# A change to a kernel

A Trainium2 kernel in raw Bass. Each change is traced through the code before it is run; then its result is given, and at the end why.

## The inputs

The reference program's inputs, by name, type and shape:

~~~text
x: float32 [8, 256, 256]
ctx_1024: float32 [8, 256, 256]
mask_BxS2_bf1: bool [8, 256]
L0_attn_w_cq: float32 [256, 96]
L0_attn_g_qnorm: float32 [96]
L0_attn_w_dq_nope: float32 [96, 512]
L0_attn_w_dq_rope: float32 [96, 1024]
L0_attn_w_ckv: float32 [256, 32]
L0_attn_g_kvnorm: float32 [32]
L0_attn_w_dk_nope: float32 [32, 512]
L0_attn_w_dv: float32 [32, 512]
L0_attn_w_krope: float32 [256, 64]
L0_attn_w_imp: float32 [256, 1]
L0_attn_w_selk: float32 [256, 1536]
L0_attn_w_selv: float32 [256, 512]
L0_attn_w_wink: float32 [256, 1536]
L0_attn_w_winv: float32 [256, 512]
L0_attn_w_gate: float32 [256, 3]
L0_attn_w_proj: float32 [512, 256]
L0_xattn_Wq: float32 [256, 256]
L0_xattn_bq: float32 [256]
L0_xattn_Wk: float32 [256, 256]
L0_xattn_bk: float32 [256]
L0_xattn_Wv: float32 [256, 256]
L0_xattn_bv: float32 [256]
L0_xattn_Wo: float32 [256, 256]
L0_xattn_bo: float32 [256]
L0_ffn_W1: float32 [8, 256, 1024]
L0_ffn_b1: float32 [8, 1024]
L0_ffn_W2: float32 [8, 1024, 256]
L0_ffn_b2: float32 [8, 256]
L0_ffn_Wr: float32 [256, 8]
L0_ffn_br: float32 [8]
~~~

## The kernel

This version passes the check below. Parts that the changes do not touch are left out, as marked.

~~~python
from contextlib import ExitStack
import numpy as np
import concourse.bass as bass
from concourse import mybir
F32 = mybir.dt.float32
F32R = mybir.dt.float32r
BF16 = mybir.dt.bfloat16
U8 = mybir.dt.uint8
ALU = mybir.AluOpType
ACT = mybir.ActivationFunctionType
AX = mybir.AxisListType.X
P = 128
NB, T, C = 8, 256, 256
NT = T // P
NC = C // P
NH = 16
HD = 32
QK = 3 * HD
HW = NH * HD
# ... lines 20 to 25 left out
NE, HID = 8, 1024
NTOK = NB * T
TILES = NTOK // P
NHT = HID // P
# ... lines 30 to 32 left out
CH = 512
NCH = NTOK // CH
# ... lines 35 to 52 left out
PR_SLOTS = 4
# ... lines 54 to 60 left out
    def __init__(self, sem, per, base=0):
        self.sem, self.per, self.base = sem, per, base
    def at(self, i, k):
        return i * self.per + (k + self.base)
class BankPlan:
    def __init__(self, full, free):
        self.full, self.free = full, free
        self.place, self.count, self.ahead = {}, {}, {}
    def add(self, name, bank, ahead=False):
        assert ahead or not self.ahead.get(bank), (name, bank)
        self.place[name] = (bank, self.count.get(bank, 0), ahead)
        self.count[bank] = self.count.get(bank, 0) + 1
        self.ahead[bank] = self.ahead.get(bank, 0) + ahead
    def bank(self, name):
        return self.place[name][0]
    def full_sem(self, name):
        return self.full[self.bank(name)]
    def free_sem(self, name):
        return self.free[self.bank(name)]
# ... lines 80 to 85 left out
    def turns(self, bank, i):
        return i * self.count[bank] + (self.ahead[bank] + PRIMED)
class Chain:
    def __init__(self, sem, per=0, i=0):
        self.sem, self.per, self.i, self.n = sem, per, i, 0
    def step(self):
        self.n += 1
        return self.sem
    def value(self):
        return self.i * self.per + self.n
# ... lines 96 to 106 left out
def block_plan(full, free):
    plan = BankPlan(full, free)
# ... lines 109 to 147 left out
def placed(nc, ctx, name, shape, dt=F32):
    gap = -(-(-nc.sbuf_base // 32) * 32) % LINE
    if gap:
        ctx.enter_context(nc.sbuf_tensor(f"{name}_gap", [P, gap // 4], F32))
    return ctx.enter_context(nc.sbuf_tensor(name, shape, dt))
class Shared:
    def __init__(self, nc, ctx):
        base = -(-nc.sbuf_base // 32) * 32
        ctx.enter_context(nc.sbuf_tensor("arena", [P, 30208], F32))
        def put(name, at, shape, dt=F32):
            return nc.alloc_sbuf_tensor_at(name, shape, dt, offset=base + at)
        self.w_qd = put("w_qd", 0, [P, 4, HW])
        self.w_kw = put("w_kw", 8192, [P, NC, 3, HW])
        self.w_ks = put("w_ks", 20480, [P, NC, 3, HW])
        self.w_vw = put("w_vw", 32768, [P, NC, HW])
        self.w_vs = put("w_vs", 36864, [P, NC, HW])
        self.x_hi = put("x_hi", 0, [P, NC, NTOK], F32R)
        self.x_lo = put("x_lo", 16384, [P, NC, NTOK], F32R)
        self.big = put("big", 32768, [P, 2, TILES * NE * NE])
        self.rot = put("rot", 40960, [P, 2, NH, P])
        self.qT = put("qT_sb", 57344, [P, NH, T])
        self.kT = put("kT_sb", 73728, [QK, NH, KEEP + T])
        self.v1 = put("v1_sb", 94208, [P, NT, HW])
        self.vw = put("vw_sb", 98304, [P, NT, HW])
        self.vs = put("vs_sb", 102400, [P, HW])
# ... lines 173 to 180 stand in the diff
        self.b1 = put("b1_sb", 102400, [P, NE, NHT])
        self.rt = put("route_t", 102656, [P, NE, TILES])
        self.lower8 = put("lower8", 103168, [P, NE, NE])
        self.st = put("st2", 103424, [P, TILES, 6])
        self.mv = put("mv2", 103808, [P, TILES, 2])
        self.ve = put("ve2", 103936, [P, TILES])
        self.rstd = put("rstd2", 104000, [P, TILES])
        self.half = put("half2", 104064, [P, TILES])
        self.x2 = put("x2", 104448, [P, TILES, C])
        def sb(name, shape, dt=F32):
            return placed(nc, ctx, name, shape, dt)
        self.ident = sb("ident", [P, P])
        self.r_raw = sb("r_raw", [P, NC, NE])
        self.r_hi = sb("r_hi", [P, NC, NE], F32R)
        self.r_lo = sb("r_lo", [P, NC, NE], F32R)
        self.b_r = sb("b_r", [P, NE])
class HandOver:
    def __init__(self, banks, rows_done, split_hi, split_lo):
        self.banks, self.rows_done, self.split_hi, self.split_lo = banks, rows_done, split_hi, split_lo
def attention_stage(nc, outer, block, sh, w):
    ctx = ExitStack()
    with ctx:
        def sb(name, shape, dt=F32):
            return placed(nc, ctx, name, shape, dt)
        def sem(name):
            return outer.enter_context(nc.semaphore(name))
        BANKS = ("S0", "S1", "S2", "S3", "T0", "T1", "O", "X")
        pst = {b: ctx.enter_context(nc.psum_tensor(f"ps_{b}", [P, 512], F32)) for b in BANKS}
        plan = block_plan({b: sem(f"full_{b}") for b in BANKS}, {b: sem(f"free_{b}") for b in BANKS})
        def ps(name):
            return pst[plan.bank(name)]
# ... lines 212 to 214 left out
        for name, bank in ((("x2T", 0, 0), "S2"), (("x2T", 0, 1), "S3"), (("x2T", 1, 0), "X"), (("x2T", 1, 1), "T1"),
                           (("x2T", 2, 0), "X"), (("x2T", 2, 1), "T1"), *((("route", j), "X") for j in range(EARLY))):
            late.add(name, bank)
# ... lines 218 to 229 left out
        w_qd, w_kw, w_vw, w_ks, w_vs = sh.w_qd, sh.w_kw, sh.w_vw, sh.w_ks, sh.w_vs
# ... lines 231 to 247 left out
        ident = sh.ident
# ... lines 249 to 277 left out
        rot, qT, kT, v1, vw, vs = sh.rot, sh.qT, sh.kT, sh.v1, sh.vw, sh.vs
# ... lines 279 to 301 left out
        def rot_part(k, n):
            if k < 3:
                at = NT * T + k * (HW // PR_SLOTS)
                part = pr[0:n, :, at:at + HW // PR_SLOTS]
                return part.rearrange("p a (h d) -> p a h d", d=HD)
# ... lines 307 to 376 left out
        def unit_part(u, c):
            kind, t = UNITS[u]
            return slice(0, P) if kind != "ks" else slice(KEEP, 2 * KEEP) if c == "b" else slice(0, KEEP)
# ... lines 380 to 382 left out
        def _(sp):
            n = 0
            def load(dst, src, signal):
                nonlocal n
                n += 1
                sp.dma_start(dst, src, allow_slow_non_contiguous=True).then_inc(signal, 16)
# ... lines 389 to 460 left out
            sp.dma_start(sh.w_raw[:, 0:2, :], w["W1"].rearrange("e (c p) h -> e p c h", p=P)[0]).then_inc(s_raw0, 16)
            sp.dma_start(sh.w_raw[:, 2:4, :].rearrange("p a (b d) -> p (a b) d", d=C),
                         w["W2"].rearrange("e (t p) d -> e p t d", p=P)[0]).then_inc(s_raw0, 16)
            sp.dma_start(sh.b1[:, :, :], w["b1"]).then_inc(s_raw0, 16)
            sp.wait_ge(s_raw0, 48)
        @block.gpsimd
        def _(pool):
# ... lines 468 to 474 left out
            pool.wait_ge(ch.sem, ch.value())
# ... lines 476 to 484 left out
            pool.wait_ge(ch.sem, ch.value())
# ... lines 486 to 491 left out
            def front(i):
# ... lines 493 to 496 left out
                def rope_sums(u):
# ... lines 498 to 508 left out
                    pool.tensor_tensor(x1_, r[0], r[2], ALU.subtract).then_inc(rope_out.sem, 1)
# ... lines 510 to 599 left out
        def _(act):
# ... lines 601 to 614 left out
            def front(i):
# ... lines 616 to 636 left out
                if i == 0:
                    act.wait_ge(s_absorb, 1)
                    act.copy(w_q[:, 3, :], pst["S0"][0:QL, :]).then_inc(s_absorbed, 1)
# ... lines 640 to 660 left out
                act.copy(xres[:, :, :], xin[:, :, :]).then_inc(xres_sb.sem, 1)
# ... lines 662 to 679 left out
            def heads_out(i, name, g):
                act.wait_ge(pv_done.sem, pv_done.at(i, NH + 8 * g + 8 if name == "ox" else 4 * g + 4))
                act.copy(oT[:, g, :], ps((name, g))[:, 0:T]).then_inc(plan.free_sem((name, g)), 1)
# ... lines 683 to 716 left out
            def cross(i, following):
# ... lines 718 to 744 left out
                def turn_probs_x(h):
# ... lines 746 to 751 left out
                    act.copy(pTx[:, h % PT_SLOTS, :], pst[turns.bank(f)][:, :]).then_inc(turns.free_sem(f), 1)
# ... lines 753 to 767 left out
            def split_high(piece):
                act.copy(sh.w_hi0[:, piece, :], sh.w_raw[:, piece, :]).then_inc(s_split0_hi, 1)
# ... lines 770 to 778 left out
            def expert_front():
                def high(j, c):
                    f = ("x2T", j, c)
                    act.wait_ge(late.full_sem(f), late.after(f, 0))
                    act.copy(sh.x_hi[:, c, CH * j:CH * j + CH], pst[late.bank(f)][:, :]).then_inc(s_hi, 1)
# ... lines 784 to 811 left out
        def _(dve):
            dve.memset(pst["T1"][:, :], 0.0).then_inc(s_wide, 1)
# ... lines 814 to 824 left out
            def split_router():
                dve.wait_ge(w_late_in, 16 * N_LATE)
                dve.tensor_copy(sh.r_hi[:, :, :], sh.r_raw[:, :, :]).then_inc(s_parity, 1)
# ... lines 828 to 830 left out
            def front(i):
                c = Chain(s_front, FRONT_STEPS, i)
                def rope_products(u, k):
# ... lines 834 to 839 left out
                    if u < 4:
                        src = split4(ps(f)[:, :])
                    else:
                        src = ps(f)[unit_part(u, "ab"[k]), :].rearrange("p (a h d) -> p a h d", a=PR_SLOTS, d=HD)
# ... lines 844 to 865 left out
                def own_scores():
# ... lines 867 to 871 left out
                    dve.wait_ge(c.sem, c.value())
# ... lines 873 to 878 left out
                dve.tensor_copy(xT[:, :, :], pst["O"][:, :].rearrange("p (c t) -> p c t", c=NC)).then_inc(xT_done.sem, 1)
# ... lines 880 to 885 left out
                for t in range(NT):
# ... lines 887 to 889 left out
                    dve.wait_ge(c.sem, c.value())
# ... lines 891 to 894 left out
                    dve.wait_ge(c.sem, c.value())
# ... lines 896 to 909 left out
                dve.wait_ge(c.sem, c.value())
# ... lines 911 to 916 left out
                dve.wait_ge(c.sem, c.value())
                dve.tensor_tensor(k1r[:, :, HD:2 * HD], ktmp[:, 0], ktmp[:, 2], ALU.subtract).then_inc(c.step(), 1)
# ... lines 919 to 925 left out
                dve.wait_ge(c.sem, c.value())
# ... lines 927 to 933 left out
                dve.wait_ge(c.sem, c.value())
# ... lines 935 to 948 left out
                dve.wait_ge(c.sem, c.value())
                dve.tensor_tensor(rank[:, :], above[:, :], level[:, :], ALU.add).then_inc(c.step(), 1)
                dve.wait_ge(c.sem, c.value())
# ... lines 952 to 963 left out
                dve.wait_ge(c.sem, c.value())
# ... lines 965 to 1037 left out
            def variance(c):
                dve.wait_ge(c.sem, c.value())
# ... lines 1040 to 1042 left out
                dve.wait_ge(c.sem, c.value())
# ... lines 1044 to 1052 left out
            def cross(i, following):
# ... lines 1054 to 1061 left out
                dve.tensor_scalar(fill, mrow[:, :], 1.0, -MASK_FILL / X_SCALE,
                                  ALU.subtract, ALU.mult).then_inc(c.step(), 1)
                dve.tensor_copy(mrowf[:, :], mrow[:, :]).then_inc(c.step(), 1)
                dve.wait_ge(c.sem, c.value())
# ... lines 1066 to 1092 left out
                def turn_probs_x(h):
# ... lines 1094 to 1099 left out
                    dve.tensor_copy(pTx[:, h % PT_SLOTS, :], pst[turns.bank(f)][:, :]).then_inc(turns.free_sem(f), 1)
# ... lines 1101 to 1161 left out
        def _(pe):
# ... lines 1163 to 1181 left out
            def product(i, name, m, n, lhs, rhs):
                pe.wait_ge(plan.free_sem(name), plan.before(name, i))
                ks = len(lhs)
                for k in range(ks):
                    last = mm(ps(name)[0:m, 0:n], lhs[k], rhs[k], k == 0, k == ks - 1)
                last.then_inc(plan.full_sem(name), 1)
# ... lines 1188 to 1337 left out
            def head_step(i, k):
# ... lines 1339 to 1349 left out
                def values(h0):
# ... lines 1351 to 1356 left out
                    if h0 % 4 + QUAD == 4 and plan.bank(("o", g)) == "X":
                        pe.sem_inc(plan.full_sem(("o", g)), 1)
                    for piece in range(6):
                        for h in heads_:
                            j = h % 4
                            o = ps(("o", g))[HD * j:HD * j + HD, 0:T]
                            col = slice(HD * h, HD * h + HD)
# ... lines 1364 to 1399 left out
            def cross(i, following):
# ... lines 1401 to 1407 left out
                def linear(name, src, wt):
                    pe.wait_ge(plan.free_sem(name), plan.before(name, i))
                    for t in range(NT):
                        for c in range(NC):
                            last = mm(ps(name)[:, T * t:T * t + C], src[:, c, P * t:P * t + P], wt[:, c, :],
                                      c == 0, c == NC - 1)
                    last.then_inc(plan.full_sem(name), 1)
                def turned_linear(name, src, wt):
                    pe.wait_ge(plan.free_sem(name), plan.before(name, i))
                    for b in range(NC):
                        for c in range(NC):
                            last = mm(ps(name)[:, T * b:T * b + T], wt[:, c, P * b:P * b + P], src[:, c, :],
# ... lines 1420 to 1435 left out
                def scores_x(h0):
# ... lines 1437 to 1441 left out
                    for q in range(NT):
                        for h in (h0, h0 + 1):
                            strip = slice(HD * (h % 4), HD * (h % 4) + HD)
                            turns, f, row_ = sx(i, h)
                            last = mm(pst[turns.bank(f)][:, T * q:T * q + T], qx[strip, a, b, P * q:P * q + P],
# ... lines 1447 to 1449 left out
                def turn_probs_x(h):
# ... lines 1451 to 1453 left out
                    for k in range(NT):
                        for q in range(NT):
                            last = pe.transpose(pst[turns.bank(f)][:, T * k + P * q:T * k + P * q + P],
# ... lines 1457 to 1503 left out
            def expert_front():
                def rows_turned(j, c):
                    f = ("x2T", j, c)
                    pe.wait_ge(late.free_sem(f), late.before(f, 0))
                    for k in range(CH // P):
                        last = pe.transpose(pst[late.bank(f)][:, P * k:P * k + P],
                                            sh.x2[:, CH // P * j + k, P * c:P * c + P], ident[:, :])
                    last.then_inc(late.full_sem(f), 1)
                def route_scores(j):
                    f = ("route", j)
                    tok = slice(CH * j, CH * j + CH)
                    terms = []
                    for c in range(NC):
                        hi, lo = sh.x_hi[:, c, tok], sh.x_lo[:, c, tok]
                        terms += [(sh.r_hi[:, c, :], hi), (sh.r_hi[:, c, :], lo), (sh.r_lo[:, c, :], hi)]
# ... lines 1519 to 1521 left out
                    for n, (a, b) in enumerate(terms):
                        last = mm(pst[late.bank(f)][0:NE, :], a, b, n == 0, n == len(terms) - 1)
# ... lines 1524 to 1556 left out
def expert_stage(nc, outer, block, sh, ends, w, shares, out):
    ctx = outer
    if True:
        def sb(name, shape, dt=F32):
            return placed(nc, ctx, name, shape, dt)
        def sem(name):
            return ctx.enter_context(nc.semaphore(name))
        BANKS = ("H0", "H1", "H2", "H3", "Y0", "Y1", "Y2", "Y3")
        pst = {b: ctx.enter_context(nc.psum_tensor(f"ps_{b}", [P, 512], F32)) for b in BANKS}
        TT = CH // P
        TILES2 = 2 * TT
        NQ = NHT // 2
        STEPS = 2 * NE
# ... lines 1570 to 1576 stand in the diff
        for c in range(NC):
            pre.add(("x2T", c), f"Y{c}")
        pre.add("scores", "Y2")
# ... lines 1580 to 1593 stand in the diff
        scaled = sb("scaled", [P, 2, CH])
        total = sb("total", [P, NC, NTOK])
        share = sh.share
        lower8, rt, half, st, mv, ve, rstd = sh.lower8, sh.rt, sh.half, sh.st, sh.mv, sh.ve, sh.rstd
        s_const = sem("consts2")
        s_hi = sem("x_hi_last")
        s_dve = sem("dve_chain2")
        s_exp = sem("route_exp")
        s_exp_in = sem("route_exp_in")
        s_rt = sem("route_done")
        s_b2 = sem("b2_in")
# ... lines 1605 to 1625 stand in the diff
            return 4 * min(g, QUADS - 2) + b + 1
        def slice_after(g):
# ... lines 1628 to 1634 stand in the diff
            return tensor[:, 0:2, :].rearrange("p c (m h) -> p (c m) h", m=2)
        w1_v = w["W1"].rearrange("e (c p) h -> e p c h", p=P)
        w2_v = w["W2"].rearrange("e (t p) d -> e p t d", p=P)
        def given_up(eng, bank):
            eng.wait_ge(*ends.banks[bank])
        @block.sync
        def _(sp):
            prime(sp, [*pre.full.values(), *pre.free.values()])
            def load(e):
                sp.dma_start(w_raw[:, 0:2, :], w1_v[e]).then_inc(raw_in, 16)
                sp.dma_start(w_raw[:, 2:4, :].rearrange("p a (b d) -> p (a b) d", d=C), w2_v[e]).then_inc(raw_in, 16)
            sp.wait_ge(ends.split_lo, 4)
            load(1)
            sp.dma_start(b2[:, :, :], w["b2"]).then_inc(s_b2, 16)
            def load_share(s):
                sp.dma_start(share[:, s % 2, :], shares[s // 2, 2 * CH * (s % 2):2 * CH * (s % 2) + 2 * CH].partition_broadcast(P)
# ... lines 1651 to 1656 left out
            for e in range(1, NE):
# ... lines 1658 to 1660 left out
                if e + 1 < NE:
                    sp.wait_ge(w_low, slices(e, NQ - 1))
# ... lines 1663 to 1672 left out
        def _(pool):
            c = Chain(s_const)
            pool.memset(lower8[:, :, :], 1.0).then_inc(c.step(), 1)
            pool.memset(half[:, :], -0.5).then_inc(c.step(), 1)
            pool.wait_ge(c.sem, c.value())
            pool.affine_select(out=lower8[:, :, :], in_=lower8[:, :, :], compare_op=ALU.is_gt, fill=0.0,
                               base=0, pattern=[[1, NE], [-1, NE]], channel_multiplier=0).then_inc(c.step(), 1)
            def rstds(j):
                tiles = slice(TT * j, TT * j + TT)
                pool.wait_ge(s_var, j + 1)
                pool.tensor_tensor(rstd[:, tiles], ve[:, tiles], half[:, tiles], ALU.pow).then_inc(s_rstd, 1)
            def low_slice(e, q):
                pool.wait_ge(w_high, slices(e, q))
# ... lines 1686 to 1693 stand in the diff
                for k in range(4):
                    pool.wait_ge(rect_sb, tiles_of(g, k + 1))
                    pool.tensor_tensor(h_lo[:, g % RING, k, :], h_sb[:, k, :], h_hi[:, g % RING, k, :].bitcast(F32),
                                       ALU.subtract).then_inc(low_sb, 1)
                if slice_after(g):
                    low_slice(*slice_after(g))
                if g >= QUADS - 2:
                    rstds(g - QUADS + 2)
            for tt in range(TILES2):
                t = TILES2 + tt
# ... lines 1704 to 1706 left out
        def _(act):
            def opening(g):
                if g == 1:
                    for c in range(NC):
                        f = ("x2T", c)
                        act.wait_ge(pre.full_sem(f), pre.after(f, 0))
                        act.copy(x_hi[:, c, CH * LAST_ROWS:NTOK], pst[pre.bank(f)][:, :]).then_inc(s_hi, 1)
                if g == 1:
                    act.wait_ge(pre.full_sem("scores"), pre.after("scores", 0))
                    act.copy(scT[:, CH * LAST_ROWS:NTOK], pst["Y2"][0:NE, :]).then_inc(pre.free_sem("scores"), 1)
                if g == 3:
                    act.wait_ge(s_exp_in, 1)
                    act.activation(small[:, 2, :], small[:, 1, :], ACT.Exp).then_inc(s_exp, 1)
                    act.wait_ge(rt_full, 1)
                    act.copy(rt_turned, pst["H3"][:, 0:P]).then_inc(rt_out, 1)
            def rectify(g, k, src):
                e, p, q = quad(g)
                bias = b1[:, e, q + NQ * (k // 2):q + NQ * (k // 2) + 1]
                if k == 0 and g >= RING:
# ... lines 1726 to 1746 stand in the diff
            def last_rows():
                for cc in range(NC):
                    f = ("x2T", cc)
                    dve.wait_ge(s_hi, cc + 1)
                    dve.tensor_tensor(x_lo[:, cc, CH * LAST_ROWS:NTOK], pst[pre.bank(f)][:, :],
                                      x_hi[:, cc, CH * LAST_ROWS:NTOK].bitcast(F32), ALU.subtract
                                      ).then_inc(pre.free_sem(f), 1)
            def sm(k):
                return small[:, k, :].rearrange("p (t e) -> p t e", e=NE)
            def pair(k, a):
                return sm(k)[:, :, :].unsqueeze(3 if a else 2).to_broadcast([P, TILES, NE, NE])
            def route():
                dve.wait_ge(pre.full_sem("route"), pre.after("route", 0))
                ins = dve.tensor_tensor(sm(0), pst["Y3"][:, 0:TILES * NE].rearrange("p (t e) -> p t e", e=NE),
                                        sh.b_r[:, :].unsqueeze(1).to_broadcast([P, TILES, NE]), ALU.add)
                ins.then_inc(pre.free_sem("route"), 1)
                dve.wait_ge(pre.free_sem("route"), pre.after("route", 0))
                v = [sh.big[:, k, :].rearrange("p (t e f) -> p t e f", e=NE, f=NE) for k in range(2)]
# ... lines 1765 to 1767 left out
                dve.wait_ge(c.sem, c.value())
                dve.tensor_tensor(v[1], v[1], lower8[:, :, :].unsqueeze(1).to_broadcast([P, TILES, NE, NE]),
                                  ALU.mult).then_inc(c.step(), 1)
                dve.wait_ge(c.sem, c.value())
                dve.tensor_tensor(v[0], v[0], v[1], ALU.add).then_inc(c.step(), 1)
                dve.wait_ge(c.sem, c.value())
                dve.tensor_reduce(small[:, 3, :], v[0].rearrange("p t e f -> p (t e) f"), AX, ALU.add).then_inc(c.step(), 1)
                dve.wait_ge(c.sem, c.value())
                dve.scalar_tensor_tensor(small[:, 4, :], small[:, 3, :], 2.0, small[:, 0, :],
                                         ALU.is_lt, ALU.mult).then_inc(c.step(), 1)
                dve.wait_ge(c.sem, c.value())
                dve.tensor_reduce(small[:, 5, 0:TILES], sm(4), AX, ALU.max).then_inc(c.step(), 1)
                dve.wait_ge(c.sem, c.value())
                dve.tensor_tensor(sm(1), sm(4), small[:, 5, 0:TILES].unsqueeze(2).to_broadcast([P, TILES, NE]),
                                  ALU.subtract).then_inc(s_exp_in, 1)
                dve.wait_ge(s_exp, 1)
                dve.tensor_reduce(small[:, 5, 0:TILES], sm(2), AX, ALU.add).then_inc(c.step(), 1)
                dve.wait_ge(c.sem, c.value())
                dve.reciprocal(small[:, 5, TILES:2 * TILES], small[:, 5, 0:TILES]).then_inc(c.step(), 1)
                dve.wait_ge(c.sem, c.value())
                dve.tensor_tensor(sm(0), sm(2),
                                  small[:, 5, TILES:2 * TILES].unsqueeze(2).to_broadcast([P, TILES, NE]),
                                  ALU.mult).then_inc(c.step(), 1)
                dve.wait_ge(c.sem, c.value())
                dve.tensor_copy(rt[:, :, :], small[:, 0, :].rearrange("p (t e) -> p e t", e=NE)
                                ).then_inc(s_rt, 1)
                dve.wait_ge(s_rt, 1)
            def variances(tiles):
                for t in tiles:
                    dve.bn_stats(st[:, t, :], x2[:, t, :]).then_inc(c.step(), 1)
                dve.wait_ge(c.sem, c.value())
                for t in tiles:
                    dve.bn_aggr(mv[:, t, :], st[:, t, :]).then_inc(c.step(), 1)
                dve.wait_ge(c.sem, c.value())
# ... lines 1802 to 1804 left out
            def normalise(tiles, turn_):
                dve.wait_ge(s_rstd, turn_ + 1)
                for t in tiles:
                    ins = dve.tensor_scalar(x2[:, t, :], x2[:, t, :], mv[:, t, 0:1], rstd[:, t:t + 1],
                                            ALU.subtract, ALU.mult)
                ins.then_inc(s_out_sb, 1)
            def output(s, b):
                e, n, o = s // 2, b // 2, b % 2
                at = 2 * CH * (s % 2) + CH * n
                to = total[:, o, at:at + CH] if e == 0 else scaled[:, o, :]
                dve.wait_ge(y_part, y_bank(NQ * s + NQ - 1, b))
                return dve.scalar_tensor_tensor(to, pst[f"Y{b}"][:, :], b2[:, e, o:o + 1],
                                                share[:, s % 2, CH * n:CH * n + CH], ALU.add, ALU.mult)
            def output_pair(s, n):
                e, at = s // 2, 2 * CH * (s % 2) + CH * n
# ... lines 1820 to 1823 left out
                for o in range(NC):
# ... lines 1825 to 1827 left out
                    else:
                        dve.tensor_tensor(total[:, o, at:at + CH], total[:, o, at:at + CH], scaled[:, o, :], ALU.add
# ... lines 1830 to 1833 left out
                else:
                    dve.wait_ge(total_done, 4 * s)
                dve.wait_ge(share_in[s % 2], 16 * (s // 2 + 1))
                output_pair(s, 0)
                output_pair(s, 1)
            def add_turned(group):
                dve.wait_ge(turn_full, group + 1)
                bank = turned_bank(group)
                for tt in range(2):
# ... lines 1843 to 1943 stand in the diff
                    add_turned(0)
                    add_turned(1)
                    dve.wait_ge(turn_read, 4)
                    variances(range(0, TT))
                if g == QUADS - 2:
                    add_turned(2)
                    add_turned(3)
                    dve.wait_ge(turn_read, TILES2)
                    variances(range(TT, TILES2))
# ... lines 1953 to 1956 left out
            dve.wait_ge(share_in[1], 16 * NE)
# ... lines 1958 to 1962 left out
            for t in range(TILES2, TILES2 + TT):
                dve.wait_ge(turn_read, t + 1)
                variances([t])
            output(last, 3).then_inc(y_read, 1)
            for o in range(NC):
                dve.wait_ge(y_read, 4 * last + 2 + o + 1)
                dve.tensor_tensor(total[:, o, NTOK - CH:NTOK], total[:, o, NTOK - CH:NTOK], scaled[:, o, :], ALU.add
# ... lines 1970 to 1974 left out
            for t in range(TILES2 + TT, TILES):
                dve.wait_ge(turn_read, t + 1)
# ... lines 1977 to 1981 left out
        def _(pe):
            def mm(out_, lhsT, rhs, start=True, stop=True):
                return pe.matmul(out_, lhsT, rhs, start=start, stop=stop)
# ... lines 1985 to 1987 left out
            def router():
                tok = slice(CH * LAST_ROWS, NTOK)
# ... lines 1990 to 1992 left out
                terms = [x for c in range(NC) for x in split_terms(
                    (sh.r_hi[:, c, :], x_hi[:, c, tok]), (sh.r_lo[:, c, :], x_lo[:, c, tok]))]
                for n, (a, b) in enumerate(terms):
                    last = mm(pst["Y2"][0:NE, :], a, b, n == 0, n == len(terms) - 1)
                last.then_inc(pre.full_sem("scores"), 1)
            def turned_scores():
                pe.wait_ge(pre.free_sem("scores"), pre.after("scores", 0))
                given_up(pe, "X")
                for t in range(TILES):
                    last = pe.transpose(pst["Y3"][:, NE * t:NE * t + NE], scT[:, P * t:P * t + P],
                                        ident[0:NE, 0:NE])
                last.then_inc(pre.full_sem("route"), 1)
            def last_rows():
                pe.wait_ge(*ends.rows_done)
                for c in range(NC):
# ... lines 2008 to 2010 left out
                    for k in range(TT):
                        last = pe.transpose(pst[pre.bank(f)][:, P * k:P * k + P],
                                            x2[:, TT * LAST_ROWS + k, P * c:P * c + P], ident[:, :])
                    last.then_inc(pre.full_sem(f), 1)
            def bank_given_back(bank):
                f = (("x2T", 0), ("x2T", 1), "scores", "route")[bank]
                pe.wait_ge(pre.free_sem(f), pre.after(f, 0))
            def passes(bank, pieces):
                terms = [x for hi, lo in pieces for x in split_terms(hi, lo)]
                for n, (a, b) in enumerate(terms):
                    last = mm(pst[f"H{bank}"][:, :], a, b, n == 0, n == len(terms) - 1)
                last.then_inc(full[bank], 1)
            def hidden_dense(g):
# ... lines 2024 to 2029 stand in the diff
                    if g == 0:
# ... lines 2031 to 2071 stand in the diff
                for g in gs:
                    e, p, q = quad(g)
                    col = slice(C * q + P * o, C * q + P * o + P)
                    for m in range(2):
                        terms += split_terms((w_hi[:, 2 + m, col], h_hi[:, g % RING, 2 * m + n, :]),
                                             (w_lo[:, 2 + m, col], h_lo[:, g % RING, 2 * m + n, :]))
                q0, q1 = quad(gs[0])[2], quad(gs[-1])[2]
                for k, (x, y) in enumerate(terms):
                    last = mm(pst[f"Y{b}"][:, :], x, y, q0 == 0 and k == 0, q1 == NQ - 1 and k == len(terms) - 1)
                last.then_inc(y_part, 1)
            def outputs(gs, banks=range(4)):
                s, q = gs[0] // NQ, gs[0] % NQ
                pe.wait_ge(low_sb, tiles_of(gs[-1], 4))
                if gs[0] == 0:
                    pe.wait_ge(ends.split_lo, 4)
# ... lines 2087 to 2092 left out
            def turned_shares():
                pe.wait_ge(s_rt, 1)
                pe.wait_ge(rect_sb, tiles_of(3, 4))
                pe.transpose(pst["H3"][:, 0:P], rt[:, :, :].rearrange("p e t -> p (e t)"), ident[:, :]).then_inc(rt_full, 1)
            def turn_total(group):
                for tt in range(2):
                    at = P * (2 * group + tt)
                    for o in range(NC):
                        last = pe.transpose(pst[turned_bank(group)][:, C * tt + P * o:C * tt + P * o + P],
                                            total[:, o, at:at + P], ident[:, :])
                last.then_inc(turn_full, 1)
            hidden_dense(0)
            hidden_dense(1)
            last_rows()
            hidden_dense(2)
            router()
            outputs([0], range(2))
            turned_scores()
            outputs([0], range(2, 4))
            outputs([1])
            for g in range(3, DENSE):
                hidden_dense(g)
                outputs([g - 1])
# ... lines 2116 to 2135 stand in the diff
            outputs(last, [3])
            pe.wait_ge(total_done, 4 * STEPS)
            for group in (6, 7):
                turn_total(group)
def build(nc, w, out):
    with ExitStack() as ctx:
        shared = Shared(nc, ctx)
        block = ctx.enter_context(nc.Block())
        ends = attention_stage(nc, ctx, block, shared, w)
        shares = nc.dram_tensor("shares", (NE, NTOK), F32).ap()
        expert_stage(nc, ctx, block, shared, ends, w, shares, out)
def _layouts(a):
    def heads(x, parts):
        return x.reshape(x.shape[0], NH, parts, HD).transpose(0, 2, 1, 3).reshape(x.shape[0], parts, HW)
    def strips(x, parts):
        return x.reshape(x.shape[0], NH, parts, HD)[:, STRIP_HEADS].transpose(0, 2, 1, 3).reshape(x.shape[0], parts, HW)
# ... lines 2152 to 2157 left out
    return {
# ... lines 2159 to 2173 left out
        "b1": g[ff + "b1"].reshape(NE, NHT, P).transpose(2, 0, 1), "b2": g[ff + "b2"].reshape(NE, NC, P).transpose(2, 0, 1),
# ... lines 2175 to 2188 left out
~~~

## The check

Each version is built for the chip and then run in the instruction-level simulator with its race detector on. The run must end, and the outputs must be finite and agree with the reference within bounds. A version can fail by a data race, a semaphore race, a deadlock, NaN or inf, wrong values, a read of memory that it has not written, or a refusal by the build. The simulator fills memory that was never written with NaN and refuses most reads of bytes that still belong to an earlier tile.

## Change 1, to the kernel above

~~~diff
--- before.py
+++ after.py
@@ -173,8 +173,6 @@
         self.w_raw = put("w_raw", 40960, [P, 4, 1024])
         self.w_hi0 = put("w_hi0", 57344, [P, 4, 1024], F32R)
         self.w_lo0 = put("w_lo0", 86016, [P, 4, 1024], F32R)
-        self.mix_hi = put("mix_hi", 73728, [P, 3, 512], F32R)
-        self.mix_lo = put("mix_lo", 79872, [P, 3, 512], F32R)
         self.turned = put("turned", 73728, [NE, NTOK])
         self.b2 = put("b2_sb", 104128, [P, NE, NC])
         self.share = put("share", 32768, [P, 2, 1024])
@@ -1570,7 +1568,7 @@
         QUADS = STEPS * NQ
         DENSE = 2 * NQ
         RING = 2
-        MIX = 3
+        PIECES = 2
         LAST_ROWS = NCH - 1
         PRE_BANKS = BANKS[4:]
         pre = BankPlan({b: sem(f"pre_full_{b}") for b in PRE_BANKS}, {b: sem(f"pre_free_{b}") for b in PRE_BANKS})
@@ -1580,14 +1578,11 @@
         pre.add("route", "Y3")
         x2, x_hi, x_lo, w_raw, ident = sh.x2, sh.x_hi, sh.x_lo, sh.w_raw, sh.ident
         scT, b1, b2 = sh.turned, sh.b1, sh.b2
-        w_hi, w_lo, mix_hi, mix_lo = sh.w_hi0, sh.w_lo0, sh.mix_hi, sh.mix_lo
+        w_hi, w_lo = sh.w_hi0, sh.w_lo0
         h_sb = sb("h_sb", [P, 4, CH])
         sb("half_line", [P, 8])
         h_hi = ctx.enter_context(nc.sbuf_tensor("h_hi", [P, RING, 4, CH], F32R))
         h_lo = ctx.enter_context(nc.sbuf_tensor("h_lo", [P, RING, 4, CH], F32R))
-        dif_hi = sb("dif_hi", [P, 2, 4, CH], F32R)
-        dif_lo = sb("dif_lo", [P, 2, 4, CH], F32R)
-        mix = sb("mix", [P, MIX, CH])
         part = sb("part", [P, 3, CH])
         small = part[:, 1:3, :].rearrange("p k n -> p (k n)")[:, 0:6 * TILES * NE].rearrange("p (k n) -> p k n", k=6)
         rt_turned = part[:, 0, 0:P]
@@ -1605,21 +1600,13 @@
         s_var, s_rstd, s_out_sb, s_out = sem("var2"), sem("rstd2_done"), sem("out_sb"), sem("out_dma")
         raw_in = sem("raw_in")
         w_high, w_low = sem("weights_high2"), sem("weights_low2")
-        dif_done = sem("differences_done")
         full = [sem(f"hidden_full_{b}") for b in "abcd"]
-        part_out, sum_out = sem("part_out"), sem("sum_out")
         rect_sb, low_sb = sem("rectified_sb"), sem("rectified_low")
         y_part, y_read, total_done = sem("y_part"), sem("y_read"), sem("total_done")
         rt_full, rt_out, s_kept, share_in = sem("rt_full"), sem("rt_out"), sem("shares_kept"), [sem(f"share_in_{n}") for n in range(2)]
         turn_full, turn_read = sem("total_turned"), sem("turned_read")
         def quad(g):
             return g // DENSE, g // NQ % 2, g % NQ
-        def twice(g, n):
-            return g + 1 if g < DENSE else DENSE + 2 * (g - DENSE) + n
-        def parts(g, n):
-            return 2 * (g - DENSE) + n
-        def sums_of(g, n):
-            return 7 * (g - DENSE) + n
         def tiles_of(g, n):
             return 4 * g + n
         def y_bank(g, b):
@@ -1628,7 +1615,7 @@
             e, q = (g - NQ - 2) // DENSE, (g - NQ - 2) % DENSE
             return (e + 1, q) if g >= NQ + 2 and q < NQ and e + 1 < NE else None
         def slices(e, q):
-            return (MIX * (NQ * (e - 1) + q + 1))
+            return PIECES * (NQ * (e - 1) + q + 1)
         def turned_bank(group):
             return ("H1", "H3", "H1", "H3", "H0", "H1", "H2", "H3")[group]
         def quarters(tensor):
@@ -1686,8 +1673,6 @@
                 cols, rows_ = slice(P * q, P * q + P), slice(C * q, C * q + C)
                 pool.tensor_tensor(quarters(w_lo)[:, :, cols], quarters(w_raw)[:, :, cols],
                                    quarters(w_hi)[:, :, cols].bitcast(F32), ALU.subtract).then_inc(w_low, 1)
-                pool.tensor_tensor(mix_lo[:, :, cols], mix[:, :, cols], mix_hi[:, :, cols].bitcast(F32),
-                                   ALU.subtract).then_inc(w_low, 1)
                 pool.tensor_tensor(w_lo[:, 2:4, rows_], w_raw[:, 2:4, rows_], w_hi[:, 2:4, rows_].bitcast(F32),
                                    ALU.subtract).then_inc(w_low, 1)
             for g in range(QUADS):
@@ -1726,21 +1711,13 @@
                     act.wait_ge(y_part, y_bank(g - RING, 3))
                 act.activation(h_hi[:, g % RING, k, :], src, ACT.Relu, bias=bias)
                 act.activation(h_sb[:, k, :], src, ACT.Relu, bias=bias).then_inc(rect_sb, 1)
-            for g in range(DENSE):
+            for g in range(QUADS):
                 for k in range(4):
                     act.wait_ge(full[k], g + 1)
                     if g:
                         act.wait_ge(low_sb, tiles_of(g - 1, k + 1))
                     rectify(g, k, pst[f"H{k}"][:, :])
                 opening(g)
-            for g in range(DENSE, QUADS):
-                act.wait_ge(full[0], twice(g, 1))
-                act.copy(part[:, 0, :], pst["H0"][:, :]).then_inc(part_out, 1)
-                act.wait_ge(full[2], twice(g, 1))
-                act.copy(part[:, 1, :], pst["H2"][:, :]).then_inc(part_out, 1)
-                for k in range(4):
-                    act.wait_ge(sum_out, sums_of(g, (1, 5, 6, 7)[k]))
-                    rectify(g, k, h_sb[:, k, :])
         @block.vector
         def _(dve):
             c = Chain(s_dve)
@@ -1843,101 +1820,20 @@
                     t = 2 * group + tt
                     dve.tensor_tensor(x2[:, t, :], pst[bank][:, C * tt:C * tt + C], x2[:, t, :], ALU.add
                                       ).then_inc(turn_read, 1)
-            def difference(out_, a, b, op=ALU.subtract):
-                return dve.tensor_tensor(out_, a, b, op).then_inc(c.step(), 1)
-            def ready():
-                dve.wait_ge(c.sem, c.value())
-            def differences(p, which):
-                xh, xl = x_hi[:, :, :].bitcast(F32), x_lo[:, :, :].bitcast(F32)
-                n1, n2 = (slice(2 * CH * p + CH * n, 2 * CH * p + CH * n + CH) for n in range(2))
-                d = [mix[:, n, :] for n in range(3)]
-                def split(n, src):
-                    ready()
-                    dve.tensor_copy(dif_hi[:, p, n, :], src).then_inc(c.step(), 1)
-                    ready()
-                    dve.tensor_tensor(dif_lo[:, p, n, :], src, dif_hi[:, p, n, :].bitcast(F32), ALU.subtract
-                                      ).then_inc(dif_done, 1)
-                if which == 0:
-                    difference(d[0], xh[:, 0, n2], xh[:, 0, n1])
-                    difference(d[1], xl[:, 0, n2], xl[:, 0, n1])
-                    ready()
-                    difference(d[0], d[0], d[1], ALU.add)
-                    split(0, d[0])
-                    difference(d[1], xh[:, 1, n2], d[0])
-                    ready()
-                    difference(d[1], d[1], xl[:, 1, n2], ALU.add)
-                    split(1, d[1])
-                else:
-                    difference(d[2], xh[:, 1, n1], d[1])
-                    ready()
-                    difference(d[2], d[2], xl[:, 1, n1], ALU.add)
-                    split(3, d[2])
-                    difference(d[0], xh[:, 1, n2], xh[:, 0, n2])
-                    difference(d[1], xl[:, 1, n2], xl[:, 0, n2])
-                    ready()
-                    difference(d[0], d[0], d[1], ALU.add)
-                    split(2, d[0])
-                    dve.wait_ge(dif_done, 4 * p + 4)
-            def mixed_weights(e):
+            def high_slice(e, q):
                 dve.wait_ge(raw_in, 32 * e)
-                ready()
-                a11, a21, a12, a22 = (quarters(w_raw)[:, n, :] for n in range(4))
-                difference(mix[:, 0, :], a21, a22, ALU.add)
-                difference(mix[:, 2, :], a11, a21)
-                ready()
-                difference(mix[:, 1, :], mix[:, 0, :], a11)
-                ready()
-                difference(a21, a12, mix[:, 1, :])
-                ready()
-            def high_slice(e, q):
                 dve.wait_ge(y_part, y_bank(DENSE * (e - 1) + NQ + q, 3))
                 cols, rows_ = slice(P * q, P * q + P), slice(C * q, C * q + C)
                 dve.tensor_copy(quarters(w_hi)[:, :, cols], quarters(w_raw)[:, :, cols]).then_inc(w_high, 1)
-                dve.tensor_copy(mix_hi[:, :, cols], mix[:, :, cols]).then_inc(w_high, 1)
                 dve.tensor_copy(w_hi[:, 2:4, rows_], w_raw[:, 2:4, rows_]).then_inc(w_high, 1)
-            def hidden_sums(g):
-                p1, p5, u = (part[:, n, :] for n in range(3))
-                c11, c12, c21, c22 = (h_sb[:, k, :] for k in range(4))
-                P1_P7, P2_P4, P5_P3, P6 = (pst[f"H{n}"][:, :] for n in range(4))
-                def sum_(out_, a, b):
-                    dve.tensor_tensor(out_, a, b, ALU.add).then_inc(sum_out, 1)
-                dve.wait_ge(full[1], twice(g, 1))
-                dve.wait_ge(part_out, parts(g, 1))
-                dve.wait_ge(low_sb, tiles_of(g - 1, 1))
-                sum_(c11, P2_P4, p1)
-                dve.wait_ge(full[3], g + 1)
-                sum_(u, P6, p1)
-                dve.wait_ge(sum_out, sums_of(g, 2))
-                dve.wait_ge(full[0], twice(g, 2))
-                dve.wait_ge(low_sb, tiles_of(g - 1, 4))
-                sum_(c22, P1_P7, u)
-                dve.wait_ge(part_out, parts(g, 2))
-                sum_(u, u, p5)
-                dve.wait_ge(sum_out, sums_of(g, 4))
-                dve.wait_ge(full[2], twice(g, 2))
-                sum_(c12, P5_P3, u)
-                dve.wait_ge(full[1], twice(g, 2))
-                sum_(c21, P2_P4, c22)
-                sum_(c22, c22, p5)
             for g in range(QUADS):
                 e, p, q = quad(g)
-                if g >= DENSE:
-                    hidden_sums(g)
-                if g == 0:
-                    dve.wait_ge(*ends.rows_done)
-                    differences(0, 0)
                 if g == 1:
                     last_rows()
-                    differences(0, 1)
                 if g == 2:
                     route()
-                if g == 3:
-                    differences(1, 0)
-                    differences(1, 1)
                 if q == 0 and g:
                     outputs(g // NQ - 1)
-                if g % DENSE == NQ + 1 and e + 1 < NE:
-                    mixed_weights(e + 1)
                 if slice_after(g):
                     high_slice(*slice_after(g))
                 if g == QUADS - 3:
@@ -2024,6 +1920,8 @@
                 e, p, q = quad(g)
                 if g == 0:
                     pe.wait_ge(ends.split_lo, 2)
+                if e and p == 0:
+                    pe.wait_ge(w_low, slices(e, q))
                 for k in range(4):
                     if (g, k) == (4, 3):
                         pe.wait_ge(rt_out, 1)
@@ -2031,41 +1929,12 @@
                         given_up(pe, f"S{k}")
                     else:
                         pe.wait_ge(rect_sb, tiles_of(g - 1, k + 1))
+                    if g > QUADS - 3 and k % 2:
+                        pe.wait_ge(turn_read, 4 * (g - QUADS + 3))
                     row = slice(CH * (k // 2) + P * q, CH * (k // 2) + P * q + P)
                     tok = slice(CH * (2 * p + k % 2), CH * (2 * p + k % 2) + CH)
                     passes(k, [((w_hi[:, c, row], x_hi[:, c, tok]), (w_lo[:, c, row], x_lo[:, c, tok]))
                                for c in range(NC)])
-            def hidden(g):
-                e, p, q = quad(g)
-                if p == 0:
-                    pe.wait_ge(w_low, slices(e, q))
-                if g in (DENSE, DENSE + NQ):
-                    pe.wait_ge(dif_done, 4 * p + 4)
-                if g == DENSE:
-                    pe.wait_ge(rect_sb, tiles_of(g - 1, 4))
-                else:
-                    pe.wait_ge(sum_out, sums_of(g - 1, 6))
-                cols = slice(P * q, P * q + P)
-                n1, n2 = (slice(CH * (2 * p + n), CH * (2 * p + n) + CH) for n in range(2))
-                a11, s4, a12, a22 = ((quarters(w_hi)[:, n, cols], quarters(w_lo)[:, n, cols]) for n in range(4))
-                s1, s2, s3 = ((mix_hi[:, n, cols], mix_lo[:, n, cols]) for n in range(3))
-                b11, b21 = ((x_hi[:, c, n1], x_lo[:, c, n1]) for c in range(NC))
-                b22 = (x_hi[:, 1, n2], x_lo[:, 1, n2])
-                t1, t2, t3, t4 = ((dif_hi[:, p, n, :], dif_lo[:, p, n, :]) for n in range(4))
-                def product(bank, a, b):
-                    passes(bank, [((a[0], b[0]), (a[1], b[1]))])
-                product(0, a11, b11)
-                product(2, s1, t1)
-                if g > QUADS - 3:
-                    pe.wait_ge(turn_read, 4 * (g - QUADS + 3))
-                product(1, a12, b21)
-                product(3, s2, t2)
-                pe.wait_ge(part_out, parts(g, 1))
-                product(0, s3, t3)
-                pe.wait_ge(part_out, parts(g, 2))
-                product(2, s4, b22)
-                pe.wait_ge(sum_out, sums_of(g, 1))
-                product(1, a22, t4)
             def output(gs, b):
                 terms = []
                 n, o = b // 2, b % 2
@@ -2116,20 +1985,20 @@
                 if g == 3:
                     turned_shares()
             for g in range(DENSE, QUADS - 3):
-                hidden(g)
+                hidden_dense(g)
                 outputs([g - 1])
             for g in (QUADS - 3, QUADS - 2):
-                hidden(g)
+                hidden_dense(g)
                 outputs([g - 1], range(2))
-                pe.wait_ge(sum_out, sums_of(g, 7))
+                pe.wait_ge(rect_sb, tiles_of(g, 4))
                 pe.wait_ge(total_done, 4 * (STEPS - 1))
                 for group in ((0, 1) if g == QUADS - 3 else (2, 3)):
                     turn_total(group)
                 outputs([g - 1], range(2, 4))
-            hidden(QUADS - 1)
+            hidden_dense(QUADS - 1)
             last = [QUADS - 2, QUADS - 1]
             outputs(last, range(3))
-            pe.wait_ge(sum_out, sums_of(QUADS - 1, 7))
+            pe.wait_ge(rect_sb, tiles_of(QUADS - 1, 4))
             pe.wait_ge(total_done, 4 * (STEPS - 1) + 2)
             for group in (4, 5):
                 turn_total(group)
~~~

### Trace

1. Hunks in order.
 - `Shared`: `mix_hi` (73728) and `mix_lo` (79872) go; `turned` stays at 73728.
 - `MIX = 3` becomes `PIECES = 2`.
 - `dif_hi`, `dif_lo` and `mix` go, so `part`, `scaled` and `total` move down.
 - Semaphores `dif_done`, `part_out`, `sum_out` and three count helpers go.
 - `slices` uses `PIECES`.
 - Pool `low_slice` loses one `w_low` step.
 - ACT runs the dense loop over all `QUADS`.
 - DVE loses `differences`, `mixed_weights`, `hidden_sums` and a `rows_done` wait; `high_slice` gains `raw_in` and loses one `w_high` step.
 - PE `hidden_dense` gains `w_low` and `turn_read` waits; `hidden` goes; the tail waits on `rect_sb`.

2. Sizes. NQ=4, DENSE=8, STEPS=16, QUADS=64. `slices(e,q) = 2*(4*(e-1)+q+1)`: (1,0)=2, (1,3)=8, (7,3)=56. `high_slice` makes two `w_high` increments and `low_slice` two `w_low`, over 28 slices: 56. The counts agree. SP's reload waits for `w_low` at `slices(e, NQ-1)`, 8 for e=1, which the pool reaches only after all its reads of `w_raw` and after the DVE copies it awaited. This closes.

3. Does `high_slice` read `w_raw` before it arrives? `raw_in` rises 32 per expert, `dve.wait_ge(raw_in, 32 * e)` needs both DMAs, and load(e+1) is issued only after the wait of step 2, so no later DMA can make up the count. `mixed_weights` was the only DVE writer into `w_raw`; it is gone, and `s4` has no reader left.

4. Does `high_slice` overwrite weights that PE still reads? Slice (1,0) comes at DVE g=6 and waits `y_part >= y_bank(4,3) = 20`. Quad 4 (e=0, p=1, q=0) is the last user of W1 columns 0:128 in each quarter and of W2 columns 0:256. Its hidden products precede `outputs([4])` on PE, and the Trainium skill's TensorE page says matmuls complete in program order. The last slice (7,3) at g=57 waits for quad 55. `hidden_dense` rows `CH*(k//2)+P*q` match `quarters(...)[:, :, cols]`. The low halves follow through `w_high`.

5. Does PE read new weights too early? With `if e and p == 0`, quad 8 waits `w_low` 2, quad 9 waits 4, quad 11 waits 8. Quads 12..15 follow quad 11. `outputs` of the same quad comes later, and the same `low_slice` covers W2. Closed by the added wait.

6. Can the slice pipeline stall? DVE g=8: `outputs(1)` needs `y_bank(7,b)`, issued after quad 8's hidden, which needs only slice (1,0) from g=6. Slice (1,2) then needs quad 6's outputs. PE quad 10 needs `w_low` 6, from pool g=8 after quad 8's four tiles. Slice (1,3) at g=9 needs quad 7's outputs; PE quad 11 needs 8, from pool g=9 after quad 9's tiles, and these depend on hidden(9) only. Every dependency points backwards.

7. ACT loop. `full[k]` receives one increment per `passes`, so quad g gives g+1; at g=63 that is 64. `h_sb` slot k is freed by `low_sb >= 4*(g-1)+k+1`. `h_hi` slot g%2 is freed at k=0 by `y_bank(g-2,3)`: g=8 waits 28, issued with quad 7's hidden; g=63 waits `y_bank(61,3)=248`, issued after hidden(62) and before hidden(63). The pool writes `h_lo` only after `rect_sb` of quad g, behind that ACT wait. PE reuses H{k} after `rect_sb >= 4*(g-1)+k+1`, incremented by the second activation that reads the bank.

8. H banks in the tail. At g=61, groups 0 and 1 go to H1 and H3 after `rect_sb >= tiles_of(61,4)=248`. Hidden(62), k=1 and 3, waits `turn_read >= 4`: two groups times two increments. At g=62 groups 2 and 3 use H1 and H3; hidden(63) waits 8. H0 and H2 are read only by ACT there. Groups 4 and 5 take H0 and H1 after `rect_sb` 256 and `total_done` 62; 6 and 7 take H2 and H3. No bank conflict follows.

9. Is there a cycle in the tail? `total_done` 60 comes from DVE `outputs(14)` at g=60, needing `y_bank(59,b)`, issued after hidden(60). PE g=61 needs `rect_sb` 248, which ACT reaches with `y_bank(59,3)`. DVE `add_turned(0)` follows. Pool `rstds(0)` at g=62 needs DVE's g=61 variances; `rstds(1)` needs g=62's, whose turn waits `rect_sb` 252 and so only low tiles of quad 61. Final `y_part` is 62*4+4=252, matching the `min(g, 62)` cap. This closes.

10. Moved buffers. The attention stage frees its SBUF before the expert stage allocates, so `part`, `scaled` and `total` may overlap its tensors. The removed region held 16384+16384+6144 bytes; the three need 6144+4096+16384=26624, so they lie inside the old `dif_hi`/`dif_lo` span. Those were first written after `rows_done`. Now DVE first writes `small` in `route()`, after `pre.full_sem("route")`; PE raises it after its own `last_rows` wait on `ends.rows_done`. ACT's `small[:,2]` follows `s_exp_in`, and `rt_turned` follows `rt_full`. `total` starts at g=4. The removed DVE wait is thus replaced transitively. `h_sb`, `h_hi` and `h_lo` precede the removal and keep their places.

11. Other readers behind removed waits. `last_rows()` on DVE has its own `s_hi` waits. `add_turned` reads `x2` after `turn_full`, again behind PE's `rows_done`. Quad 4 reads the last 512 tokens of `x_hi`/`x_lo`; `bank_given_back` waits `pre.free_sem(("x2T", c))`, raised by the very subtract that writes `x_lo`, though its call is unprinted. The wait in `router()` is unprinted as well; both uses are unchanged and quad 4 was already dense.

12. Does faster DVE or PE progress break Y reuse? The `y_read` waits in the unprinted `outputs` lines are unchanged and already served s=1 in dense form. `y_part` still counts one per bank. `(4,3)` waits `rt_out`, and no other quad meets the turned shares in H3.

13. Operands and values. Each bank gets two pieces times three terms, start at n=0 and stop at n=5, 512 fp32 columns, one bank. `b1[:, e, q+4*(k//2)]` fits the row halves. The fast product scheme is replaced by the direct one, which loses no accuracy. SBUF use shrinks; a possible `part_gap` is under a line. No printed line still names a removed helper.

14. Weighing. The riskiest new accesses are `high_slice` straight from `w_raw`, closed by `raw_in` with the `w_low` reload gate, and the moved `part`/`total`, closed by `rows_done` through PE. Counts, banks and tail order hold. The remaining risk sits in unprinted lines. The forecast is a pass.

Verdict before the run: it passes the check (chance of passing: 90 in 100).

### Result

The version passed the check. It also gave the right result on a Trainium2 chip.

## Why change 1 passed

A near version deadlocked:

~~~text
DeadlockException: Deadlock detected!
simulate(): machine quiescent with 54 timeline(s) still parked — deadlock:
  core 0 I-15578: parked on SemWait { wait: SyncWait { sync_type: semaphore, id: 218, ant_name: Some("rt_out"), wait_mode: sem_ge_imm, wait_value: Some(1), wait_reg: None }, receive_overhead_ns: 0 }
  core 0 I-15672: parked on SemWait { wait: SyncWait { sync_type: semaphore, id: 212, ant_name: Some("rectified_sb"), wait_mode: sem_ge_imm, wait_value: Some(9), wait_reg: None }, receive_overhead_ns: 35 }
[cut]
~~~

From that version to this one:

~~~diff
--- before.py
+++ after.py
@@ -1829,5 +1829,4 @@
             for g in range(QUADS):
                 e, p, q = quad(g)
-                dve.wait_ge(rect_sb, tiles_of(g, 4))
                 if g == 1:
                     last_rows()
~~~

The tightest place is the opening, where DVE must reach `route()` before quad 2 is rectified. ACT's `rectify(2, 0, ...)` waits for `y_part` at `y_bank(0, 3)` = 4. PE computes bank Y3 in `outputs([0], range(2, 4))`, after `turned_scores()` put the route scores there. `bank_given_back` names "route" for bank 3 (its call is not printed), and after the `prime` call on SP (its body is not printed) only DVE's `route()` at g=2 is seen to increment `pre.free_sem("route")`.

The near version put `dve.wait_ge(rect_sb, tiles_of(g, 4))` at the top of the DVE loop. At g=2 it asks for 12. ACT cannot pass 8 without `y_part` 4, PE cannot give it without `route()`, and DVE cannot enter `route()` without 12. The message fits: I-15672 is parked on `rectified_sb` at 9, that is `tiles_of(2, 1)`, so the count stood below 9. Its engine is not named; Pool at g=2 and PE for quad 3 both wait for 9. I-15578 waits for `rt_out`.

Here DVE has no such wait, and the loop enters `route()` on `pre.full_sem("route")`. From quad 8 on, the counts (`PIECES = 2`, `rect_sb`, `y_part`) agree. The deciding rule, that a wait must not depend on work behind it, comes from code and message.

The trace in hindsight. No single step decided it; steps 2 to 10 closed the changed counts, banks and buffers. The cycle shown by the near run, DVE's `route()` against ACT's `y_part` 4, was never traced: step 6 begins at g=8. One false step: step 6, "these depend on hidden(9) only"; `rectify(9, 0, ...)` also waits for `y_part` at `y_bank(7, 3)` = 32, and the tiles wait for `low_sb`. Both point backwards, so its conclusion stands. Steps 11 and 12 rest on left-out waits, and step 13's three terms per piece on the unprinted `split_terms`. The pass settles these doubts for the simulator, and the correct chip result supports them.

To carry over. When one engine's loop is shortened or gated in a change to a multi-engine pipeline, trace the opening quads too: list what the engine still has to release (here `route()` freeing Y3) before any count it would wait on can rise.
